# A change to a kernel

A Trainium2 kernel in raw Bass. Each change is traced through the code before it is run; then its result is given, and at the end why.

## The inputs

From the reference program:

~~~python
kernel_name = 'mk_decoder_preln_d2_seqx_r8_7bdd04'
~~~

The reference program's inputs, by name, type and shape:

~~~text
x: float32 [2, 512, 128]
ctx_1024: float32 [2, 154, 128]
L0_attn_w_qkv: float32 [3072, 128]
L0_attn_w_out: float32 [128, 1024]
L0_xattn_Wq: float32 [128, 128]
L0_xattn_bq: float32 [128]
L0_xattn_Wk: float32 [128, 128]
L0_xattn_bk: float32 [128]
L0_xattn_Wv: float32 [128, 128]
L0_xattn_bv: float32 [128]
L0_xattn_Wo: float32 [128, 128]
L0_xattn_bo: float32 [128]
L0_ffn_w_gate: float32 [352, 128]
L0_ffn_w_up: float32 [352, 128]
L0_ffn_w_down: float32 [128, 352]
L1_attn_Wq: float32 [6, 128, 128]
L1_attn_bq: float32 [6, 128]
L1_attn_Wk: float32 [6, 128, 128]
L1_attn_bk: float32 [6, 128]
L1_attn_Wv: float32 [6, 128, 128]
L1_attn_bv: float32 [6, 128]
L1_attn_Wo: float32 [6, 128, 128]
L1_attn_bo: float32 [6, 128]
L1_attn_omega: float32 [6, 8, 8]
L1_attn_g1: float32 [6, 128]
L1_attn_be1: float32 [6, 128]
L1_attn_W1: float32 [6, 128, 512]
L1_attn_bf1: float32 [6, 512]
L1_attn_W2: float32 [6, 512, 128]
L1_attn_bf2: float32 [6, 128]
L1_attn_g2: float32 [6, 128]
L1_attn_be2: float32 [6, 128]
L1_xattn_Wq: float32 [128, 128]
L1_xattn_bq: float32 [128]
L1_xattn_Wk: float32 [128, 128]
L1_xattn_bk: float32 [128]
L1_xattn_Wv: float32 [128, 128]
L1_xattn_bv: float32 [128]
L1_xattn_Wo: float32 [128, 128]
L1_xattn_bo: float32 [128]
L1_ffn_Wqkv: float32 [6, 128, 3072]
L1_ffn_q_scale: float32 [6, 64]
L1_ffn_k_scale: float32 [6, 64]
L1_ffn_Wo: float32 [6, 1024, 128]
L1_ffn_ln_g: float32 [6, 128]
L1_ffn_ln_b: float32 [6, 128]
L1_ffn_W1: float32 [6, 128, 682]
L1_ffn_b1: float32 [6, 682]
L1_ffn_W2: float32 [6, 341, 128]
L1_ffn_b2: float32 [6, 128]
~~~

## The kernel

This version passes the check below. Parts that the changes do not touch are left out, as marked.

~~~python
import math
from contextlib import ExitStack
import concourse.bass as bass
from concourse import mybir
F32 = mybir.dt.float32
BF16 = mybir.dt.bfloat16
I32 = mybir.dt.int32
ALU = mybir.AluOpType
ACT = mybir.ActivationFunctionType
AX = mybir.AxisListType.X
B, T, C = 2, 512, 128
N = B * T
NT = T // 128
S = 154
SH = S // 2
H, D = 16, 64
# ... lines 17 to 23 left out
HS, DS = 16, 8
DFF = 512
LAYERS = 6
# ... lines 27 to 34 left out
    def mark(self, key=None):
        self.n += 1
        if key is not None:
            assert key not in self.seen, key
            self.seen.add(key)
            self.book[key] = self.n
        return self.sem, 1
    def at(self, key):
        return self.sem, self.book.get(key, 1)
def build(nc, A, out, book):
    nc.disable_value_cache = True
    with ExitStack() as c:
# ... lines 47 to 52 left out
        ps = c.enter_context(nc.psum_tensor("ps", [128, 8, 512], F32))
# ... lines 54 to 63 left out
        xn = sb("xn", [128, B, T])
        big = sb("big", [128, 42580])
        class Area:
            def __init__(self, at=0):
                self.at = at
            def __call__(self, *dims):
                n = math.prod(dims)
                v = big[:, self.at:self.at + n]
                self.at += n
                assert self.at <= 42580, self.at
                if len(dims) == 2:
                    return v.rearrange("p (a b) -> p a b", a=dims[0])
                if len(dims) == 3:
                    return v.rearrange("p (a b c) -> p a b c", a=dims[0], b=dims[1])
                return v
        full = [sg(f"full{k}") for k in range(8)]
        free = [sg(f"free{k}") for k in range(8)]
# ... lines 81 to 83 left out
        centred, squared, rooted, normed = sg("centred"), sg("squared"), sg("rooted"), sg("normed")
        x_new = sg("x_new")
        def take(pe, *banks):
            for k in banks:
                t = taken[k]
                if t.n > 0:
                    pe.wait_ge(free[k].sem, t.n)
                t.mark()
# ... lines 92 to 94 left out
        def read(eng, bank, sgn, key):
            eng.wait_ge(*sgn.at(key))
            eng.sem_inc(free[bank].mark()[0], 1)
        def norm_mean_pe(pe, key, b, bank, src, wait=()):
            for w in wait:
                pe.wait_ge(*w)
            take(pe, bank)
            pe.matmul(ps[:, bank, :], mean_m[:, :], src, start=True, stop=True).then_inc(*full[bank].mark((key, b, "mean")))
        def norm_var_pe(pe, key, b, bank):
            pe.wait_ge(*squared.at((key, b)))
            take(pe, bank)
            pe.matmul(ps[:, bank, :], mean_m[:, :], sq[:, b, :], start=True, stop=True).then_inc(*full[bank].mark((key, b, "var")))
        def norm_pe(pe, key, b, bank, src, wait=()):
            norm_mean_pe(pe, key, b, bank, src, wait)
            norm_var_pe(pe, key, b, bank)
        def norm_sub_dve(dve, key, b, bank, src):
            dve.wait_ge(*full[bank].at((key, b, "mean")))
            dve.tensor_tensor(xc[:, b, :], src, ps[:, bank, :], ALU.subtract).then_inc(*centred.mark((key, b)))
            dve.wait_ge(*centred.at((key, b)))
        def norm_mul_dve(dve, key, b, out_=None):
            dve.wait_ge(*rooted.at((key, b)))
            dve.tensor_tensor(xn[:, b, :] if out_ is None else out_, xc[:, b, :], rs[:, b, :], ALU.mult).then_inc(*normed.mark((key, b)))
        def norm_dve(dve, key, b, bank, src, out_=None):
            norm_sub_dve(dve, key, b, bank, src)
            norm_mul_dve(dve, key, b, out_)
        def norm_sq_act(act, key, b, bank):
            act.wait_ge(*centred.at((key, b)))
            act.sem_inc(free[bank].mark()[0], 1)
            act.activation(sq[:, b, :], xc[:, b, :], ACT.Square).then_inc(*squared.mark((key, b)))
        def norm_root_act(act, key, b, bank, eps, scale=1.0):
            act.wait_ge(*full[bank].at((key, b, "var")))
            step(act, act_step, act.activation(rs[:, b, :], ps[:, bank, :], ACT.Ln, bias=eps5[:, eps:eps + 1], scale=scale))
            act.sem_inc(free[bank].mark()[0], 1)
            act.activation(rs[:, b, :], rs[:, b, :], ACT.Exp, scale=-0.5).then_inc(*rooted.mark((key, b)))
        def norm_act(act, key, b, bank, eps, scale=1.0):
# ... lines 130 to 186 left out
        V_BANK, V_PREV, V_LAST = (4, 4, 4, 4, 4, 5, 6, 5), {1: 0, 2: 1, 3: 2, 4: 3, 7: 5}, (4, 6, 7)
# ... lines 188 to 198 left out
        def a_v_pe(pe, key, b, i):
            kv = V_BANK[i]
# ... lines 201 to 204 left out
            hf, t = i // NT, i % NT
# ... lines 206 to 285 left out
        def a_mask_pe(pe, key, b, p, l2):
# ... lines 287 to 294 left out
            else:
                for c_ in range(2):
                    for h in range(2):
                        rows, cs = slice(64 * h, 64 * h + 64), slice(64 * c_, 64 * c_ + 64)
                        pe.matmul(ps[cs, h, 0:4 * KW], identb[rows, rows], band[rows, c_, :], start=True, stop=False,
                                  tile_position=(64 * h, 64 * c_))
# ... lines 301 to 329 left out
        def a_values_pe(pe, key, b, p):
# ... lines 331 to 338 left out
            for j in range(4):
                for c_ in range(2):
                    m = j + 4 * c_
                    vv = V if j % 2 else V2
                    for h in range(2):
                        last = pe.matmul(ps[64 * h:64 * h + 64, 6, 64 * m:64 * m + 64], vv[:, m // 2, 128 * p + 64 * h:128 * p + 64 * h + 64],
                                         PT[:, 2 * (p % 2) + c_, 256 * h + 64 * j:256 * h + 64 * j + 64], start=True, stop=True,
                                         tile_position=(0, 64 * h))
# ... lines 347 to 403 left out
        def a_v_act(act, key, b, i):
            hf, t, kv = i // NT, i % NT, V_BANK[i]
# ... lines 406 to 632 left out
        def v2_sp(sp, key, b, i):
            hf, t = i // NT, i % NT
# ... lines 635 to 639 left out
        def attn_sp(sp, key, b, l2, loads=None):
# ... lines 641 to 663 left out
        cols = lambda b: slice(T * b, T * b + T)
# ... lines 665 to 673 left out
        ctxT = keep(B, S)
        Bw = keep(4, C)
        Bb = keep(4)
        Ew = keep(4, C)
        Eb = keep(4)
        hmask = keep(4)
        rem_in = keep(1)
        ones_m = keep(4, 32)
        ones_r = keep(32)
        sel = keep(4, 128)
# ... lines 684 to 686 left out
        a2 = Area()
        qtB = a2(B, T)
        ktB = a2(B, S)
        vtB = a2(B, 2, C)
        sc_ = a2(TILES, S)
        rem = a2(TILES, S)
        pe_ = a2(TILES, S)
        pr_ = a2(TILES, S)
# ... lines 695 to 705 left out
        qa = a2(1408)
        qu = a2(1408)
# ... lines 708 to 718 stand in the diff
        rd, aT = big[:, 34816:34816 + T], big[:, 34816 + T:34816 + 2 * T]
        q_ready, k_ready, vv_ready = sg("q_ready"), sg("k_ready"), sg("vv_ready")
        picked, b_exp, b_prob, b_turn, b_ctx = sg("picked"), sg("b_exp"), sg("b_prob"), sg("b_turn"), sg("b_ctx")
        b_score, b_top, b_neg, b_inv = sg("b_score"), sg("b_top"), sg("b_neg"), sg("b_inv")
        b_normed = sg("b_normed")
        w_scaled, q4, q4_w, turned4, expg, hgate = sg("w_scaled"), sg("q4"), sg("q4_w"), sg("turned4"), sg("expg"), sg("hgate")
# ... lines 725 to 759 stand in the diff
            pe.matmul(ps[:, bank, :], w, src, start=True, stop=True).then_inc(*full[bank].mark((key, b, "y")))
        def out_dve(dve, key, b, bias, bank):
            dve.wait_ge(*full[bank].at((key, b, "y")))
            dve.scalar_tensor_tensor(x[:, cols(b)], ps[:, bank, :], bias, x[:, cols(b)], ALU.add, ALU.add)\
                .then_inc(*x_new.mark((key, b)))
            read(dve, bank, x_new, (key, b))
        B_SUM, B_DEN, B_Y = (2, 0), (3, 1), (4, 5)
        def b_qkv_pe(pe, b):
            pe.wait_ge(*normed.at(("B1", b)))
            take(pe, 0)
            pe.matmul(ps[:, 0, :], Bw[:, 0, :], xn[:, b, :], start=True, stop=True).then_inc(*full[0].mark(("B", b, "q")))
            take(pe, 1)
            pe.matmul(ps[:, 1, 0:S], Bw[:, 1, :], ctxT[:, b, :], start=True, stop=True).then_inc(*full[1].mark(("B", b, "k")))
            take(pe, 6 + b)
            for hf in range(2):
                last = pe.matmul(ps[0:SH, 6 + b, 128 * hf:128 * hf + 128], ctxT[:, b, SH * hf:SH * hf + SH], Bw[:, 2, :], start=True, stop=True)
            last.then_inc(*full[6 + b].mark(("B", b, "v")))
        def b_score_pe(pe, b):
            pe.wait_ge(*q_ready.at(("B", b)))
            pe.wait_ge(*k_ready.at(("B", b)))
# ... lines 780 to 792 left out
        def b_values_pe(pe, n):
            b, t = n // NT, n % NT
            pe.wait_ge(*b_turn.at(n))
            if t == 0:
                pe.wait_ge(*vv_ready.at(("B", b)))
# ... lines 798 to 1061 left out
        def c_h_dve(dve, b):
            for half in range(2):
# ... lines 1064 to 1068 left out
                dve.tensor_tensor(h_, e_, gate, ALU.mult).then_inc(*h_gated.mark((b, half)))
                dve.wait_ge(*h_gated.at((b, half)))
                for k in gates:
                    dve.sem_inc(free[k].mark()[0], 1)
                for i, k in enumerate(ups):
                    dve.wait_ge(*full[k].at(("C", b, 2 * half + i, 1)))
                dve.tensor_tensor(h_, h_, up, ALU.mult).then_inc(*hgate.mark((b, half)))
                dve.wait_ge(*hgate.at((b, half)))
                for k in ups:
                    dve.sem_inc(free[k].mark()[0], 1)
# ... lines 1079 to 1083 left out
        def c_out_dve(dve, b):
            dve.wait_ge(*full[3].at(("C", b, "y")))
            dve.tensor_tensor(x[:, cols(b)], x[:, cols(b)], ps[:, 3, :], ALU.add).then_inc(*x_new.mark(("C", b)))
            read(dve, 3, x_new, ("C", b))
        def c_dve(dve):
            c_x_dve(dve, 0, lambda: out_dve(dve, "B", 1, Bb[:, 3:4], B_Y[1]))
            norm_dve(dve, "C1", 1, 7, x[:, cols(1)])
# ... lines 1091 to 1096 left out
            norm_sub_dve(dve, "D0", 0, 4, x[:, cols(0)])
            step(dve, dve_step, dve.memset(den_eps, 1e-6))
            dve.wait_ge(d_const, 64)
            d_om_dve(dve, 0)
            c_out_dve(dve, 1)
# ... lines 1102 to 1150 stand in the diff
                for c_ in range(4):
# ... lines 1152 to 1160 stand in the diff
                    last.then_inc(*full[6 + den].mark(("E", b, "o", den)))
                elif den:
                    last.then_inc(*e_used.mark((b, i)))
# ... lines 1164 to 1189 stand in the diff
        def e_act(act):
            for b in range(B):
                act.wait_ge(*full[0].at(("E", b, "max")))
                act.activation(mT, ps[:, 0, :], ACT.Copy, scale=-1.0).then_inc(*e_neg.mark(b))
                read(act, 0, e_neg, b)
                if b == 0:
                    norm_sq_act(act, "E1", 1, 6)
                else:
                    norm_sq_act(act, "F0", 0, 6)
                for i in range(5):
                    if i >= 2:
                        act.wait_ge(*e_used.at((b, i - 2)))
# ... lines 1202 to 1208 stand in the diff
                    if i == 0:
                        if b == 0:
# ... lines 1211 to 1251 stand in the diff
            dve.wait_ge(*normed.at(("F0", 0)))
            shift_dve(dve, 0, (moved, 1))
            f_tab_dve(dve, 0)
            e_divide_dve(dve, 1)
# ... lines 1256 to 1264 stand in the diff
        vv_one = sg("vv_one")
        a4 = Area()
        o = a4(N)
# ... lines 1268 to 1270 left out
        omr = a4(DS)
# ... lines 1272 to 1282 left out
        DW2 = a4(8, C)
# ... lines 1284 to 1286 left out
        VP = HS * (C + DS)
        Qz = Area(10740)(B, 4, T)
# ... lines 1289 to 1296 left out
        rel = Qz
        om_ready, d_q, d_k, d_v, d_sq = sg("om_ready"), sg("d_q"), sg("d_k"), sg("d_v"), sg("d_sq")
        phi, ktok, own_only, state, masked, d_norm = sg("phi"), sg("ktok"), sg("own_only"), sg("state"), sg("masked"), sg("d_norm")
        summed, den_copied = sg("summed"), sg("den_copied")
        affine, relued = sg("affine"), sg("relued")
# ... lines 1302 to 1308 left out
        HALVES = B * LAYERS
# ... lines 1310 to 1351 left out
                          start=False, stop=True, tile_position=(64 * g, 0)).then_inc(*full[k].mark(("D", l, b, "phi", j, g)))
# ... lines 1353 to 1393 left out
        def d_num_pe(pe, l, b, ch):
# ... lines 1395 to 1402 left out
            pe.wait_ge(*masked.at((l, b, ch, 3)))
# ... lines 1404 to 1412 left out
        def d_bias_pe(pe, l, b):
            ff_wait(pe, l)
            pe.wait_ge(*den_copied.at((l, b)))
            pe.matmul(ps[:, 5, 0:2], centre_m[:, :], Db[:, l % 2, 0:6:5], start=True, stop=True).then_inc(*full[5].mark(("D", "bias", l)))
        def d_out_pe(pe, l, c_):
            if B * l + c_ >= 1:
                pe.wait_ge(*rooted.at(("D2", *before(l, c_))))
            else:
                pe.wait_ge(*centred.at(("D0", 1)))
            pe.matmul(ps[:, 4, :], centre_m[:, :], o[:, cols(c_)], start=True, stop=False)
            pe.wait_ge(*wo_centred.at(l))
            pe.wait_ge(*d_norm.at((l, c_)))
            pe.matmul(ps[:, 4, :], DWo[:, l % 2, :], num_a[:, c_, :], start=False, stop=True).then_inc(*full[4].mark(("D", l, c_, "wo")))
        def d_var1_pe(pe, l, c_):
            pe.wait_ge(*squared.at(("D1", l, c_)))
            if c_ == 0:
                pe.wait_ge(*bias_centred.at(l))
            else:
                pe.wait_ge(*den_copied.at((l, c_)))
            pe.matmul(ps[:, 5, :], mean_m[:, :], sq[:, c_, :], start=True, stop=True).then_inc(*full[5].mark(("D1", l, c_, "var")))
        def d_up_pe(pe, l, c_, f_):
            if f_ < 2:
                pe.wait_ge(*affine.at((l, c_)))
            else:
# ... lines 1437 to 1451 stand in the diff
            pe.matmul(ps[:, 4, :], mean_m[:, :], sq[:, c_, :], start=True, stop=True).then_inc(*full[4].mark(("D2", l, c_, "var")))
        def d0_mean_pe(pe):
            pe.wait_ge(*x_new.at(("C", 1)))
            pe.matmul(ps[:, 4, :], mean_m[:, :], x[:, cols(1)], start=True, stop=True).then_inc(*full[4].mark(("D0", 1, "mean")))
# ... lines 1456 to 1461 left out
        def d0_root_act(act):
            act.wait_ge(*full[5].at(("D0", 1, "var")))
            step(act, act_step, act.activation(rs[:, 1, :], ps[:, 5, :], ACT.Ln, bias=eps5[:, 0:1]))
            act.activation(rs[:, 1, :], rs[:, 1, :], ACT.Exp, scale=-0.5).then_inc(*rooted.mark(("D0", 1)))
        def d0_mul_dve(dve):
            norm_mul_dve(dve, "D0", 1, o[:, cols(1)])
            dve.wait_ge(*normed.at(("D0", 1)))
            dve.sem_inc(o_ready, 1)
        def d_pe_half(pe, h):
# ... lines 1471 to 1473 left out
            if tl:
                d_out_pe(pe, *tl)
            else:
                d0_mean_pe(pe)
# ... lines 1478 to 1485 stand in the diff
                d_phi_pe(pe, *hd, 0)
                d_kt_pe(pe, *hd)
            if not tl:
                d0_var_pe(pe)
            if tl:
                d_up_pe(pe, *tl, 0)
# ... lines 1492 to 1499 stand in the diff
            if hd:
                d_state_pe(pe, *hd)
                d_scores_pe(pe, *hd, 1)
            if tl:
                d_down_pe(pe, *tl, hd)
            if hd:
# ... lines 1506 to 1513 stand in the diff
                d_scores_pe(pe, *hd, 3)
                d_num_pe(pe, *hd, 2)
                d_den_pe(pe, *hd)
# ... lines 1517 to 1527 stand in the diff
                act.activation(dsq[:, b, j, :], dq[:, b, j, :], ACT.Square).then_inc(*d_sq.mark((l, b, j)))
        def d_kf_act(act, l, b):
            for g in range(2):
                k = phi_bank[1][g]
                act.wait_ge(*full[k].at(("D", l, b, "phi", 1, g)))
                act.activation(Kf[b][:, g, :], ps[:, k, :], ACT.Exp, bias=eps5[:, 2:3]).then_inc(*phi.mark((l, b, 1, g)))
        def d_qz_act(act, l, b, g, odd):
# ... lines 1535 to 1537 left out
            ins = act.activation(Qz[:, b, 2 * g + odd, :], ps[:, k, :], ACT.Exp, bias=eps5[:, 4 + odd:5 + odd])
            if odd:
                ins.then_inc(*phi.mark((l, b, 0, g)))
        def d_kt_act(act, l, b):
            for g in range(2):
                act.wait_ge(*full[6 + g].at(("D", l, b, "kt", g)))
                act.activation(Kt[:, 3 * b:3 * b + 3, 128 * g:128 * g + 128], ps[:, 6 + g, 0:384].rearrange("p (a c) -> p a c", a=3),
                               ACT.Copy).then_inc(*ktok.mark((l, b, g)))
        def d_den_act(act, l, b):
            act.wait_ge(*full[5].at(("D", l, b, "den")))
            act.activation(recd[:, b, :], ps[:, 5, :], ACT.Ln, bias=den_eps).then_inc(*den_copied.mark((l, b)))
            act.wait_ge(*den_copied.at((l, b)))
            act.activation(recd[:, b, :], recd[:, b, :], ACT.Exp, scale=-1.0).then_inc(*d_inverted.mark((l, b)))
        def d_sq_norm_act(act, key, l, c_):
            act.wait_ge(*centred.at((key, l, c_)))
            act.activation(sq[:, c_, :], xc[:, c_, :], ACT.Square).then_inc(*squared.mark((key, l, c_)))
        def d_rsqrt_act(act, key, l, c_, bank):
            act.wait_ge(*full[bank].at((key, l, c_, "var")))
            step(act, act_step, act.activation(rs[:, c_, :], ps[:, bank, :], ACT.Ln, bias=eps5[:, 0:1]))
            act.activation(rs[:, c_, :], rs[:, c_, :], ACT.Exp, scale=-0.5).then_inc(*rooted.mark((key, l, c_)))
        def d_h1_act(act, l, c_):
            ff_wait(act, l)
            act.wait_ge(*normed.at(("D1", l, c_)))
            act.activation(h1[:, c_, :], xn[:, c_, :], ACT.Identity, bias=Db[:, l % 2, 2:3], scale=Db[:, l % 2, 1:2]).then_inc(*affine.mark((l, c_)))
        def d_o_act(act, l, c_):
            act.wait_ge(*normed.at(("D2", l, c_)))
            act.activation(o[:, cols(c_)], xn[:, c_, :], ACT.Identity, bias=Db[:, l % 2, 4:5], scale=Db[:, l % 2, 3:4]).then_inc(o_ready, 1)
        def d_relu_act(act, l, c_, f_):
            k = 4 + f_ % 2
            act.wait_ge(*full[k].at(("D", l, c_, "f", f_)))
            act.activation(rel[:, c_, f_, :], ps[:, k, :], ACT.Relu, bias=Db[:, l % 2, 6 + f_:7 + f_]).then_inc(*relued.mark((l, c_, f_)))
        def d_act_half(act, h):
# ... lines 1570 to 1572 left out
            if tl:
                d_sq_norm_act(act, "D1", *tl)
# ... lines 1575 to 1577 left out
                d_kf_act(act, *hd)
            if tl:
# ... lines 1580 to 1587 stand in the diff
                d_qz_act(act, *hd, 0, 1)
                d_qz_act(act, *hd, 1, 0)
# ... lines 1590 to 1592 left out
            if tl:
                d_relu_act(act, *tl, 0)
# ... lines 1595 to 1617 stand in the diff
                dve.tensor_scalar(dq[:, b, j, :], ps[:, qk_bank[j], :], DS ** -0.25, Dqk[:, 2 + j:3 + j], ALU.mult, ALU.add).then_inc(*done.mark((l, b)))
        def d_v_dve(dve, l, b):
            dve.wait_ge(d_zero, 16 * B * NT)
            dve.wait_ge(*full[2].at(("D", l, b, "v")))
            dve.tensor_tensor(Vz[:, NT * b:NT * b + NT, :].rearrange("p t (h w) -> p t h w", h=HS)[:, :, :, 0:DS],
                              ps[:, 2, :].rearrange("p (t h d) -> p t h d", t=NT, d=DS),
                              bv.rearrange("p (h d) -> p h d", d=DS).unsqueeze(1).to_broadcast([128, NT, HS, DS]),
                              ALU.add).then_inc(*d_v.mark((l, b)))
        def d_scan_dve(dve, l, b, g):
# ... lines 1627 to 1629 left out
            step(dve, dve_step, dve.tensor_tensor_scan(dsq[:, b, 1 - g, :], Kf[b][:, g, :], Kf[b][:, g, :], 0.0, ALU.add, ALU.max))
        def d_sum_dve(dve, l, b, g):
            dve.wait_ge(*q_full.at((l, b, g)))
            ins = dve.tensor_tensor(dsq[:, b, 1 - g, :], dsq[:, b, 1 - g, :], Qf[:, b, g, :], ALU.mult)
            if g == 1:
                ins.then_inc(*summed.mark((l, b)))
        def d_state_dve(dve, l, b):
            dve.wait_ge(*full[7].at(("D", l, b, "st")))
            dve.tensor_tensor(st[:, 3 * b:3 * b + 3, :].rearrange("p c (g d) -> p (c g) d", g=2), ps[:, 7, 0:384].rearrange("p (c d) -> p c d", d=64),
                              own.unsqueeze(1).to_broadcast([128, 6, 64]), ALU.mult).then_inc(*own_only.mark((l, b)))
            dve.wait_ge(*own_only.at((l, b)))
            dve.sem_inc(state.mark((l, b, 0))[0], 1)
            for ch in range(1, 3):
                dve.tensor_tensor(st[:, 3 * b + ch, :], st[:, 3 * b + ch - 1, :], st[:, 3 * b + ch, :], ALU.add).then_inc(*state.mark((l, b, ch)))
                dve.wait_ge(*state.at((l, b, ch)))
        def d_mask_dve(dve, l, b, ch):
# ... lines 1646 to 1649 left out
            for r in range(4):
                dve.wait_ge(*full[r].at(("D", l, b, ch, r)))
                dve.tensor_tensor(sT[:, ch % 2, r, :].rearrange("p (g i) -> p g i", g=4), ps[:, r, :].rearrange("p (g i) -> p g i", g=4),
                                  tri.unsqueeze(1).to_broadcast([128, 4, 128]), ALU.mult).then_inc(*masked.mark((l, b, ch, r)))
        def d_a_dve(dve, l, c_):
            dve.wait_ge(*full[6].at(("D", l, c_, "num", NT - 1)))
            dve.wait_ge(*d_inverted.at((l, c_)))
            dve.tensor_tensor(num_a[:, c_, :], ps[:, 6, :], recd[:, c_, :], ALU.mult).then_inc(*d_norm.mark((l, c_)))
        def d_centre_dve(dve, key, l, c_, bank, done, w):
            dve.wait_ge(*full[bank].at(("D", l, c_, done)))
            dve.tensor_scalar(xc[:, c_, :], ps[:, bank, :], Dbc[:, l % 2, w:w + 1], None, ALU.add).then_inc(*centred.mark((key, l, c_)))
        def d_wo_dve(dve, l):
# ... lines 1662 to 1665 left out
            step(dve, dve_step, dve.tensor_scalar(Dmean, Dmean, 1.0 / C, None, ALU.mult))
            dve.tensor_scalar(Wl, Wl, Dmean[:, 4:5], None, ALU.subtract).then_inc(*wo_centred.mark(l))
            dve.tensor_tensor(W2l, W2l, Dmean[:, 0:4].unsqueeze(2).to_broadcast([128, 4, C]), ALU.subtract).then_inc(*w2_centred.mark(l))
        def d_bias_dve(dve, l):
            dve.wait_ge(*full[5].at(("D", "bias", l)))
            dve.tensor_copy(Dbc[:, l % 2, :], ps[:, 5, 0:2]).then_inc(*bias_centred.mark(l))
            dve.wait_ge(*bias_centred.at(l))
        def d_om_dve(dve, l):
# ... lines 1674 to 1676 left out
            step(dve, dve_step, dve.tensor_scalar(Dqk[:, 2:4], Dqk[:, 0:2], DS ** -0.25, None, ALU.mult))
            dve.tensor_tensor(Om.rearrange("p (a d) -> p a d", d=DS), OmS.rearrange("p (a d) -> p a d", d=DS),
                              omr.unsqueeze(1).to_broadcast([128, 2 * HS, DS]), ALU.mult).then_inc(*om_ready.mark(l))
        def d_scale_norm_dve(dve, key, l, c_):
            dve.wait_ge(*rooted.at((key, l, c_)))
            dve.tensor_tensor(xn[:, c_, :], xc[:, c_, :], rs[:, c_, :], ALU.mult).then_inc(*normed.mark((key, l, c_)))
        def d_sum_x_dve(dve, b):
            o_wait(dve, LAYERS, b)
            dve.tensor_tensor(x[:, cols(b)], x[:, cols(b)], o[:, cols(b)], ALU.add).then_inc(*x_new.mark(("D", b)))
        def d_dve_half(dve, h):
            hd, tl = head_of(h), tail_of(h)
            if tl:
# ... lines 1689 to 1698 stand in the diff
                d_centre_dve(dve, "D1", *tl, 4, "wo", 0)
            if not tl:
                norm_sub_dve(dve, "D0", 1, 4, x[:, cols(1)])
            if hd:
                d_v_dve(dve, *hd)
                if hd[1] == 0:
                    d_wo_dve(dve, hd[0])
# ... lines 1706 to 1713 stand in the diff
                if not tl:
                    d0_mul_dve(dve)
# ... lines 1716 to 1718 left out
                d_sum_dve(dve, *hd, 1)
            if tl:
# ... lines 1721 to 1728 stand in the diff
                d_mask_dve(dve, *hd, 3)
                if hd[1] == 1 and hd[0] + 1 < LAYERS:
                    d_om_dve(dve, hd[0] + 1)
        def d_pool(pool):
            for h in range(HALVES):
                l, b = head_of(h)
# ... lines 1735 to 1744 stand in the diff
            rows = slice(128 * l, 128 * l + 128)
            for dst, src in ((Dw.rearrange("p a b -> p (a b)"), A["D_w"][rows, 0:3 * C]), (Dqk[:, 0:2], A["D_qk"][rows, :]), (omr, A["D_om"][rows, :]),
                             (bv, A["D_bv"][rows, :])):
                sp.dma_start(dst, src).then_inc(qkv_in, 16)
        def ff_weights_d(sp, l):
            rows, i = slice(128 * l, 128 * l + 128), l % 2
            for dst, src in ((DWo[:, i, :], A["D_w"][rows, 3 * C:4 * C]), (Db[:, i, :], A["D_b"][rows, :]), (DW1[:, i, :], A["D_w1"][rows, :]),
                             (DW2[:, 4 * i:4 * i + 4, :].rearrange("p a b -> p (a b)"), A["D_w2"][rows, :])):
                sp.dma_start(dst, src).then_inc(ff_in[i], 16)
        def d_sp(sp):
            sp.wait_ge(*x_new.at(("A", 1)))
            for n in range(B * NT):
                sp.dma_start(Vz[:, n, :], A["zero"]).then_inc(d_zero, 16)
            sp.wait_ge(*x_new.at(("B", 1)))
# ... lines 1759 to 1765 left out
            for l in range(LAYERS - 1):
# ... lines 1767 to 1869 left out
        def f_tab_act(act, l, i):
            act.wait_ge(scl_in, 16 * (l + 1))
            act.wait_ge(*k_part.at((("F", l - 1), B - 1, NP - 1, 1)))
            for j in (2 * i, 2 * i + 1):
                ins = act.activation(tab[:, j, :], tab0[:, j, :], ACT.Copy, scale=scl[:, i:i + 1])
# ... lines 1875 to 1904 left out
            dve.tensor_tensor(x[:, cols(1)], ps[:, 6, :], frs, ALU.mult).then_inc(*normed.mark(("F0", 1)))
# ... lines 1906 to 1924 left out
        def f_tab_dve(dve, l):
            dve.wait_ge(scl_in, 16 * (l + 1))
            dve.wait_ge(f_const, 80)
            for j in range(4):
                ins = dve.tensor_scalar(tab[:, j, :], tab0[:, j, :], scl[:, j // 2:j // 2 + 1], None, ALU.mult)
# ... lines 1930 to 2074 left out
def more(a, f, np):
# ... lines 2076 to 2083 left out
    a["ones_m"] = np.tile(np.arange(32) // DS == np.arange(4)[:, None], (128, 1, 1)).astype(np.float32)
# ... lines 2085 to 2087 left out
    for j, n in enumerate(("gate", "up")):
        for ch in range(3):
            part = f("L0_ffn_w_" + n)[128 * ch:128 * ch + 128]
# ... lines 2091 to 2096 left out
    rows = lambda v: v.reshape(-1, v.shape[-1])
# ... lines 2098 to 2118 left out
    def parts(v):
# ... lines 2120 to 2130 left out
def kernel(**inp):
# ... lines 2132 to 2150 left out
    part = np.arange(128) % 32 // 8
# ... lines 2152 to 2183 left out
~~~

## The check

Each version is built for the chip and then run in the instruction-level simulator with its race detector on. The run must end, and the outputs must be finite and agree with the reference within bounds. A version can fail by a data race, a semaphore race, a deadlock, NaN or inf, wrong values, a read of memory that it has not written, or a refusal by the build. The simulator fills memory that was never written with NaN and refuses most reads of bytes that still belong to an earlier tile.

## Change 1, to the kernel above

~~~diff
--- before.py
+++ after.py
@@ -708,11 +708,12 @@
         qb = a2(2, 88)
         eg = a2(NT, I0)
         a3 = Area(24576)
-        qt = a3(T)
-        kt = a3(S)
-        VE = a3(4, 160)
-        VR = a3(4, 32)
-        KB = a3(4, S)
+        a5 = Area(4096)
+        qtE = [a(T) for a in (a3, a5)]
+        ktE = [a(S) for a in (a3, a5)]
+        VE = [a(4, 160) for a in (a3, a5)]
+        VR = [a(4, 32) for a in (a3, a5)]
+        KB = [a(4, S) for a in (a3, a5)]
         PT_ = a3(8, T)
         mx = a3(NT, 128)
         mT = a3(T)
@@ -725,35 +726,36 @@
         h_gated, sil_step, pool_step = sg("h_gated"), sg("sil_step"), sg("pool_step")
         kb_ready, e_max, e_neg, e_exp, e_used = sg("kb_ready"), sg("e_max"), sg("e_neg"), sg("e_exp"), sg("e_used")
         e_inv, e_norm = sg("e_inv"), sg("e_norm")
-        def qkv_pe(pe, key, b, w):
-            pe.wait_ge(*normed.at((key + "1", b)))
-            take(pe, 0)
-            pe.matmul(ps[:, 0, :], w[:, 0, :], xn[:, b, :], start=True, stop=True).then_inc(*full[0].mark((key, b, "q")))
+        def e_kv_pe(pe, b):
             take(pe, 1)
-            pe.matmul(ps[:, 1, 0:S], w[:, 1, :], ctxT[:, b, :], start=True, stop=True).then_inc(*full[1].mark((key, b, "k")))
+            pe.matmul(ps[:, 1, 0:S], Ew[:, 1, :], ctxT[:, b, :], start=True, stop=True)
+            pe.matmul(ps[:, 1, 256:384], ctxT[:, b, 0:128], Ew[:, 2, :], start=True, stop=True)
+            for i in range(4):
+                last = pe.matmul(ps[32 * i:32 * i + 32, 1, 384:512], ctxT[:, b, S - 32:S], Ew[:, 2, :],
+                                 start=True, stop=True, tile_position=(0, 32 * i))
+            last.then_inc(*full[1].mark(("E", b, "kv")))
+        def e_q_pe(pe, b):
+            pe.wait_ge(*normed.at(("E1", b)))
             take(pe, 2)
-            pe.matmul(ps[:, 2, 0:128], ctxT[:, b, 0:128], w[:, 2, :], start=True, stop=True)
-            for i in range(4):
-                last = pe.matmul(ps[32 * i:32 * i + 32, 2, 128:256], ctxT[:, b, S - 32:S], w[:, 2, :],
-                                 start=True, stop=True, tile_position=(0, 32 * i))
-            last.then_inc(*full[2].mark((key, b, "v")))
-        def qkv_act(act, key, b, bias):
-            act.wait_ge(*full[0].at((key, b, "q")))
-            act.activation(qt, ps[:, 0, :], ACT.Identity, bias=bias[:, 0:1]).then_inc(*q_ready.mark((key, b)))
-            read(act, 0, q_ready, (key, b))
-            act.wait_ge(*full[1].at((key, b, "k")))
-            act.activation(kt, ps[:, 1, 0:S], ACT.Identity, bias=bias[:, 1:2]).then_inc(*k_ready.mark((key, b)))
-            read(act, 1, k_ready, (key, b))
-            act.wait_ge(*full[2].at((key, b, "v")))
-            act.activation(VE.rearrange("p c (i w) -> p c i w", w=40)[:, :, :, 0:DS],
-                           ps[:, 2, 0:128].rearrange("p (c i d) -> p c i d", c=4, i=4), ACT.Copy)
+            pe.matmul(ps[:, 2, :], Ew[:, 0, :], xn[:, b, :], start=True, stop=True).then_inc(*full[2].mark(("E", b, "q")))
+        def e_k_act(act, b):
+            act.wait_ge(*full[1].at(("E", b, "kv")))
+            act.activation(ktE[b], ps[:, 1, 0:S], ACT.Identity, bias=Eb[:, 1:2]).then_inc(*k_ready.mark(("E", b)))
+        def e_q_act(act, b):
+            act.wait_ge(*full[2].at(("E", b, "q")))
+            act.activation(qtE[b], ps[:, 2, :], ACT.Identity, bias=Eb[:, 0:1]).then_inc(*q_ready.mark(("E", b)))
+            read(act, 2, q_ready, ("E", b))
+        def e_v_act(act, b):
+            act.wait_ge(*vv_one.at(("zero", b)))
+            act.activation(VE[b].rearrange("p c (i w) -> p c i w", w=40)[:, :, :, 0:DS],
+                           ps[:, 1, 256:384].rearrange("p (c i d) -> p c i d", c=4, i=4), ACT.Copy)
             for i in range(4):
                 rows = slice(32 * i, 32 * i + 32)
-                ins = act.activation(VR[rows, :, DS * i:DS * i + DS],
-                                     ps[rows, 2, 128:256].rearrange("p (c w) -> p c w", c=4)[:, :, DS * i:DS * i + DS],
+                ins = act.activation(VR[b][rows, :, DS * i:DS * i + DS],
+                                     ps[rows, 1, 384:512].rearrange("p (c w) -> p c w", c=4)[:, :, DS * i:DS * i + DS],
                                      ACT.Copy, scale=rem_in[rows, 0:1])
-            ins.then_inc(*vv_ready.mark((key, b)))
-            read(act, 2, vv_ready, (key, b))
+            ins.then_inc(*vv_ready.mark(("E", b)))
+            read(act, 1, vv_ready, ("E", b))
         def out_pe(pe, key, b, w, src, wait, bank):
             pe.wait_ge(*wait)
             take(pe, bank)
@@ -1102,49 +1104,53 @@
             norm_mul_dve(dve, "D0", 0, o[:, cols(0)])
             dve.wait_ge(*normed.at(("D0", 0)))
             dve.sem_inc(o_ready, 1)
-        E_OUT = (3, 5)
-        def e_max_pe(pe, b):
+        E_OUT = (5, 5)
+        def e_max_pe(pe, b, u):
+            t, j, hf = u // 4, u // 2 % 2, u % 2
+            if u == 0:
+                pe.wait_ge(*q_ready.at(("E", b)))
+                pe.wait_ge(*kb_ready.at(b))
+            if u < 2:
+                take(pe, 2 * hf, 2 * hf + 1)
+            else:
+                pe.wait_ge(*e_max.at((b, u - 2)))
+            for r in (2 * hf, 2 * hf + 1):
+                rows = slice(32 * r, 32 * r + 32)
+                last = pe.matmul(ps[:, r, 0:2 * S], qtE[b][rows, 128 * t:128 * t + 128],
+                                 KB[b][rows, 2 * j:2 * j + 2, :].rearrange("p a b -> p (a b)"),
+                                 start=True, stop=True, tile_position=(32 * r, 0))
+            last.then_inc(*full[2 * hf + 1].mark(("E", b, "u", u)))
+        def e_turn_pe(pe, b):
             for t in range(NT):
-                if (b, t) == (1, 1):
-                    e_y_pe(pe, 0)
-                for j in range(2):
-                    for r in range(4):
-                        take(pe, 4 * j + r)
-                    for r in range(4):
-                        rows = slice(32 * r, 32 * r + 32)
-                        last = pe.matmul(ps[:, 4 * j + r, 0:2 * S], qt[rows, 128 * t:128 * t + 128],
-                                         KB[rows, 2 * j:2 * j + 2, :].rearrange("p a b -> p (a b)"),
-                                         start=True, stop=True, tile_position=(32 * r, 0))
-                    last.then_inc(*full[4 * j + 3].mark(("E", b, t, j)))
-            for t in range(NT):
-                pe.wait_ge(*e_max.at((b, t, 1)))
+                pe.wait_ge(*e_max.at((b, 4 * t + 3)))
                 if t == 0:
                     take(pe, 0)
                 last = pe.transpose(ps[:, 0, 128 * t:128 * t + 128], mx[:, t, :], ident[:, :])
             last.then_inc(*full[0].mark(("E", b, "max")))
-        def e_bank(i, c_):
-            return (1 + 4 * i + c_) % 6
+        def e_bank(b, i, c_):
+            return (1 + 4 * i + c_ + (2 if b == 0 and i >= 3 else 0)) % 6
         def e_score_pe(pe, b, i):
             for c_ in range(4):
-                take(pe, e_bank(i, c_))
+                take(pe, e_bank(b, i, c_))
             for add in range(2):
                 if add and i == 0:
                     pe.wait_ge(*e_neg.at(b))
-                mov = mT if add else qt
+                mov = mT if add else qtE[b]
                 for part in range(1 if i < 4 else 4):
                     for c_ in range(4):
-                        rows, k = slice(32 * c_, 32 * c_ + 32), e_bank(i, c_)
+                        rows, k = slice(32 * c_, 32 * c_ + 32), e_bank(b, i, c_)
                         if i < 4:
-                            w = sel[rows, i, :] if add else KB[rows, i, 0:128]
+                            w = sel[rows, i, :] if add else KB[b][rows, i, 0:128]
                             last = pe.matmul(ps[:, k, :], w, mov[rows, :], start=not add, stop=bool(add), tile_position=(32 * c_, 0))
                         else:
-                            w = sel[rows, part, 0:32] if add else KB[rows, part, S - 32:S]
+                            w = sel[rows, part, 0:32] if add else KB[b][rows, part, S - 32:S]
                             last = pe.matmul(ps[32 * part:32 * part + 32, k, :], w, mov[rows, :], start=not add, stop=bool(add),
                                              tile_position=(32 * c_, 32 * part))
                         if add and part == (0 if i < 4 else 3):
                             last.then_inc(*full[k].mark(("E", b, "s", i, c_)))
         def e_out_pe(pe, b, i):
             if i == 0:
+                pe.wait_ge(*vv_ready.at(("E", b)))
                 take(pe, 6)
                 take(pe, 7)
             for den in range(2):
@@ -1152,9 +1158,9 @@
                     if not den:
                         pe.wait_ge(*e_exp.at((b, i, c_)))
                     if i < 4:
-                        w = ones_m[:, i, :] if den else VE[:, c_, 32 * i:32 * i + 32]
+                        w = ones_m[:, i, :] if den else VE[b][:, c_, 32 * i:32 * i + 32]
                     else:
-                        w = ones_r if den else VR[:, c_, :]
+                        w = ones_r if den else VR[b][:, c_, :]
                     last = pe.matmul(ps[32 * c_:32 * c_ + 32, 6 + den, :], w, PT_[:, 4 * (i % 2) + c_, :],
                                      start=i == 0, stop=i == 4, tile_position=(0, 32 * c_))
                 if i == 4:
@@ -1164,26 +1170,33 @@
         def e_y_pe(pe, b):
             out_pe(pe, "E", b, Ew[:, 3, :], aT, b_ctx.at(("E", b)), E_OUT[b])
         def e_pe(pe):
-            for b in range(B):
-                pe.wait_ge(*q_ready.at(("E", b)))
-                pe.wait_ge(*kb_ready.at(b))
-                e_max_pe(pe, b)
-                if b == 0:
-                    norm_mean_pe(pe, "E1", 1, 6, x[:, cols(1)], (x_new.at(("D", 1)),))
-                else:
-                    norm_mean_pe(pe, "F0", 0, 6, x[:, cols(0)], (x_new.at(("E", 0)),))
-                pe.wait_ge(*vv_ready.at(("E", b)))
-                e_score_pe(pe, b, 0)
-                if b == 0:
-                    norm_var_pe(pe, "E1", 1, 7)
-                else:
-                    norm_var_pe(pe, "F0", 0, 7)
-                for i in range(5):
-                    if i < 4:
-                        e_score_pe(pe, b, i + 1)
-                    e_out_pe(pe, b, i)
-                if b == 0:
-                    qkv_pe(pe, "E", 1, Ew)
+            e_turn_pe(pe, 0)
+            norm_mean_pe(pe, "E1", 1, 6, x[:, cols(1)], (x_new.at(("D", 1)),))
+            e_score_pe(pe, 0, 0)
+            norm_var_pe(pe, "E1", 1, 7)
+            e_score_pe(pe, 0, 1)
+            e_out_pe(pe, 0, 0)
+            e_score_pe(pe, 0, 2)
+            e_out_pe(pe, 0, 1)
+            e_kv_pe(pe, 1)
+            e_q_pe(pe, 1)
+            e_score_pe(pe, 0, 3)
+            e_out_pe(pe, 0, 2)
+            e_score_pe(pe, 0, 4)
+            e_out_pe(pe, 0, 3)
+            e_out_pe(pe, 0, 4)
+            for u in range(4 * NT):
+                if u == 8:
+                    e_y_pe(pe, 0)
+                e_max_pe(pe, 1, u)
+            e_turn_pe(pe, 1)
+            norm_mean_pe(pe, "F0", 0, 6, x[:, cols(0)], (x_new.at(("E", 0)),))
+            e_score_pe(pe, 1, 0)
+            norm_var_pe(pe, "F0", 0, 7)
+            for i in range(5):
+                if i < 4:
+                    e_score_pe(pe, 1, i + 1)
+                e_out_pe(pe, 1, i)
         def e_bias_act(act, b):
             act.wait_ge(*e_norm.at(b))
             act.activation(aT, aT, ACT.Identity, bias=Eb[:, 2:3]).then_inc(*b_ctx.mark(("E", b)))
@@ -1202,7 +1215,7 @@
                     elif b > 0 and i == 0:
                         act.wait_ge(*full[7].at(("E", b - 1, "o", 1)))
                     for c_ in range(4):
-                        k = e_bank(i, c_)
+                        k = e_bank(b, i, c_)
                         act.wait_ge(*full[k].at(("E", b, "s", i, c_)))
                         act.activation(PT_[:, 4 * (i % 2) + c_, :], ps[:, k, :], ACT.Exp, scale=DS ** -0.5).then_inc(*e_exp.mark((b, i, c_)))
                         read(act, k, e_exp, (b, i, c_))
@@ -1211,41 +1224,42 @@
                             norm_root_act(act, "E1", 1, 7, 0)
                         else:
                             norm_root_act(act, "F0", 0, 7, 0)
+                    if (b, i) == (0, 2):
+                        e_k_act(act, 1)
+                        e_q_act(act, 1)
+                        e_v_act(act, 1)
                 act.wait_ge(*full[7].at(("E", b, "o", 1)))
                 step(act, act_step, act.activation(rd, ps[:, 7, :], ACT.Ln))
                 act.sem_inc(free[7].mark()[0], 1)
                 act.activation(rd, rd, ACT.Exp, scale=-1.0).then_inc(*e_inv.mark(b))
                 if b == 0:
-                    qkv_act(act, "E", 1, Eb)
                     e_bias_act(act, 0)
         def e_kb_dve(dve, b):
             dve.wait_ge(*k_ready.at(("E", b)))
-            dve.tensor_tensor(KB, kt.unsqueeze(1).to_broadcast([128, 4, S]), hmask.unsqueeze(2).to_broadcast([128, 4, S]), ALU.mult)\
+            dve.tensor_tensor(KB[b], ktE[b].unsqueeze(1).to_broadcast([128, 4, S]), hmask.unsqueeze(2).to_broadcast([128, 4, S]), ALU.mult)\
                 .then_inc(*kb_ready.mark(b))
-        def e_max_dve(dve, b):
-            for t in range(NT):
-                for j in range(2):
-                    dve.wait_ge(*full[4 * j + 3].at(("E", b, t, j)))
-                    dve.tensor_reduce(mx[:, t, :].rearrange("p (r i) -> p r i", r=4)[:, :, 2 * j:2 * j + 2],
-                                      ps[:, 4 * j:4 * j + 4, 0:2 * S].rearrange("p r (i k) -> p r i k", i=2), AX, ALU.max)\
-                        .then_inc(*e_max.mark((b, t, j)))
-                    dve.wait_ge(*e_max.at((b, t, j)))
-                    for r in range(4):
-                        dve.sem_inc(free[4 * j + r].mark()[0], 1)
-                if (b, t) == (1, 0):
-                    out_dve(dve, "E", 0, Eb[:, 3:4], E_OUT[0])
+        def e_max_dve(dve, b, u):
+            t, j, hf = u // 4, u // 2 % 2, u % 2
+            dve.wait_ge(*full[2 * hf + 1].at(("E", b, "u", u)))
+            dve.tensor_reduce(mx[:, t, :].rearrange("p (r i) -> p r i", r=4)[:, 2 * hf:2 * hf + 2, 2 * j:2 * j + 2],
+                              ps[:, 2 * hf:2 * hf + 2, 0:2 * S].rearrange("p r (i k) -> p r i k", i=2), AX, ALU.max).then_inc(*e_max.mark((b, u)))
+            if u >= 4 * NT - 2:
+                for r in (2 * hf, 2 * hf + 1):
+                    read(dve, r, e_max, (b, u))
         def e_divide_dve(dve, b):
             dve.wait_ge(*e_inv.at(b))
             dve.wait_ge(*full[6].at(("E", b, "o", 0)))
             dve.tensor_tensor(aT, ps[:, 6, :], rd, ALU.mult).then_inc(*e_norm.mark(b))
             read(dve, 6, e_norm, b)
         def e_dve(dve):
-            dve.wait_ge(*vv_one.at("zero"))
-            e_max_dve(dve, 0)
             norm_dve(dve, "E1", 1, 6, x[:, cols(1)])
-            e_divide_dve(dve, 0)
             e_kb_dve(dve, 1)
-            e_max_dve(dve, 1)
+            for u in range(4 * NT):
+                if u == 4:
+                    e_divide_dve(dve, 0)
+                if u == 10:
+                    out_dve(dve, "E", 0, Eb[:, 3:4], E_OUT[0])
+                e_max_dve(dve, 1, u)
             norm_sub_dve(dve, "F0", 0, 6, x[:, cols(0)])
             aside_dve(dve, 0)
             norm_mul_dve(dve, "F0", 0, x[:, cols(0)])
@@ -1256,9 +1270,12 @@
         def e_pool(pool):
             pool.wait_ge(*x_new.at(("D", 0)))
             pool.memset(mx, 0.0)
-            pool.memset(VE, 0.0)
-            pool.memset(VR, 0.0).then_inc(*vv_one.mark("zero"))
+            pool.memset(VE[0], 0.0)
+            pool.memset(VR[0], 0.0).then_inc(*vv_one.mark(("zero", 0)))
             pool.wait_ge(*x_new.at(("D", 1)))
+            pool.memset(VE[1], 0.0)
+            pool.memset(VR[1], 0.0).then_inc(*vv_one.mark(("zero", 1)))
+            pool.wait_ge(*vv_one.at(("zero", 1)))
             step(pool, pool_step, pool.memset(xsh[64:128, :, 0:1], 0.0))
             pool.memset(P, 0.0)
             pool.memset(V2, 0.0).then_inc(*zeroed.mark("F"))
@@ -1437,15 +1454,18 @@
                 pe.wait_ge(*relued.at((l, c_, f_ - 2)))
             k = 4 + f_ % 2
             pe.matmul(ps[:, k, :], DW1[:, l % 2, 128 * f_:128 * f_ + 128], h1[:, c_, :], start=True, stop=True).then_inc(*full[k].mark(("D", l, c_, "f", f_)))
-        def d_down_pe(pe, l, c_, nxt):
+        def d_down_part_pe(pe, l, c_, f_):
+            pe.wait_ge(*relued.at((l, c_, f_)))
+            last = pe.matmul(ps[:, 7, :], DW2[:, 4 * (l % 2) + f_, :], rel[:, c_, f_, :], start=False, stop=f_ == 3)
+            if f_ == 3:
+                last.then_inc(*full[7].mark(("D", l, c_, "f2")))
+        def d_down_pe(pe, l, c_, nxt, parts=range(4)):
             if nxt:
                 pe.wait_ge(*own_only.at(nxt))
             pe.matmul(ps[:, 7, :], centre_m[:, :], h1[:, c_, :], start=True, stop=False)
             pe.wait_ge(*w2_centred.at(l))
-            for f_ in range(4):
-                pe.wait_ge(*relued.at((l, c_, f_)))
-                last = pe.matmul(ps[:, 7, :], DW2[:, 4 * (l % 2) + f_, :], rel[:, c_, f_, :], start=False, stop=f_ == 3)
-            last.then_inc(*full[7].mark(("D", l, c_, "f2")))
+            for f_ in parts:
+                d_down_part_pe(pe, l, c_, f_)
         def d_var2_pe(pe, l, c_):
             pe.wait_ge(*squared.at(("D2", l, c_)))
             pe.wait_ge(*relued.at((l, c_, 2)))
@@ -1478,8 +1498,6 @@
             if hd:
                 d_v_pe(pe, *hd)
                 d_phi_pe(pe, *hd, 1)
-            else:
-                norm_mean_pe(pe, "E1", 0, 0, x[:, cols(0)], (x_new.at(("D", 0)),))
             if tl:
                 d_var1_pe(pe, *tl)
             if hd:
@@ -1492,8 +1510,6 @@
                 d_up_pe(pe, *tl, 1)
             if hd:
                 d_scores_pe(pe, *hd, 0)
-            else:
-                norm_var_pe(pe, "E1", 0, 0)
             if tl:
                 d_up_pe(pe, *tl, 2)
                 d_up_pe(pe, *tl, 3)
@@ -1506,8 +1522,6 @@
                 d_num_pe(pe, *hd, 0)
                 d_scores_pe(pe, *hd, 2)
                 d_num_pe(pe, *hd, 1)
-            else:
-                qkv_pe(pe, "E", 0, Ew)
             if tl:
                 d_var2_pe(pe, *tl)
             if hd:
@@ -1517,11 +1531,35 @@
                 d_num_pe(pe, *hd, 3)
                 if hd[1] == 0:
                     d_bias_pe(pe, *hd)
+        def d_last_pe(pe, l, c_):
+            norm_mean_pe(pe, "E1", 0, 0, x[:, cols(0)], (x_new.at(("D", 0)),))
+            e_kv_pe(pe, 0)
+            d_out_pe(pe, l, c_)
+            norm_var_pe(pe, "E1", 0, 0)
+            d_var1_pe(pe, l, c_)
+            e_q_pe(pe, 0)
+            e_max_pe(pe, 0, 0)
+            e_max_pe(pe, 0, 1)
+            for f_ in range(4):
+                d_up_pe(pe, l, c_, f_)
+                if f_ > 0:
+                    e_max_pe(pe, 0, 1 + f_)
+            e_max_pe(pe, 0, 5)
+            d_down_pe(pe, l, c_, None, range(1))
+            for f_ in range(1, 4):
+                e_max_pe(pe, 0, 5 + f_)
+                d_down_part_pe(pe, l, c_, f_)
+            for u in range(9, 13):
+                e_max_pe(pe, 0, u)
+            d_var2_pe(pe, l, c_)
+            for u in range(13, 16):
+                e_max_pe(pe, 0, u)
         def d_pe(pe):
             pe.wait_ge(d_const, 64)
             take(pe, *range(8))
-            for h in range(HALVES + 1):
+            for h in range(HALVES):
                 d_pe_half(pe, h)
+            d_last_pe(pe, LAYERS - 1, B - 1)
         def d_sq_act(act, l, b):
             for j, done in ((1, d_k), (0, d_q)):
                 act.wait_ge(*done.at((l, b)))
@@ -1580,8 +1618,6 @@
                 d_rsqrt_act(act, "D1", *tl, 5)
             if hd:
                 d_qz_act(act, *hd, 0, 0)
-            else:
-                norm_sq_act(act, "E1", 0, 0)
             if tl:
                 d_h1_act(act, *tl)
             if hd:
@@ -1595,23 +1631,33 @@
                 d_relu_act(act, *tl, 1)
             if hd:
                 d_kt_act(act, *hd)
-            else:
-                norm_root_act(act, "E1", 0, 0, 0)
             if tl:
                 d_relu_act(act, *tl, 2)
                 d_relu_act(act, *tl, 3)
-            if not hd:
-                act.wait_ge(*vv_one.at("zero"))
-                qkv_act(act, "E", 0, Eb)
             if tl:
                 d_sq_norm_act(act, "D2", *tl)
                 d_rsqrt_act(act, "D2", *tl, 4)
                 d_o_act(act, *tl)
             if hd:
                 d_den_act(act, *hd)
+        def d_last_act(act, l, c_):
+            norm_sq_act(act, "E1", 0, 0)
+            e_k_act(act, 0)
+            e_v_act(act, 0)
+            d_sq_norm_act(act, "D1", l, c_)
+            norm_root_act(act, "E1", 0, 0, 0)
+            d_rsqrt_act(act, "D1", l, c_, 5)
+            e_q_act(act, 0)
+            d_h1_act(act, l, c_)
+            for f_ in range(4):
+                d_relu_act(act, l, c_, f_)
+            d_sq_norm_act(act, "D2", l, c_)
+            d_rsqrt_act(act, "D2", l, c_, 4)
+            d_o_act(act, l, c_)
         def d_act(act):
-            for h in range(HALVES + 1):
+            for h in range(HALVES):
                 d_act_half(act, h)
+            d_last_act(act, LAYERS - 1, B - 1)
         def d_qk_dve(dve, l, b):
             for j, done in ((1, d_k), (0, d_q)):
                 dve.wait_ge(*full[qk_bank[j]].at(("D", l, b, "qk", j)))
@@ -1689,10 +1735,6 @@
                 d_a_dve(dve, *tl)
             if hd:
                 d_qk_dve(dve, *hd)
-            else:
-                for k in range(4):
-                    dve.sem_inc(free[k].mark()[0], 1)
-                d_sum_x_dve(dve, 0)
             if tl:
                 if tl[1] == 0:
                     d_bias_dve(dve, tl[0])
@@ -1706,8 +1748,6 @@
                 d_scan_dve(dve, *hd, 0)
             if tl:
                 d_scale_norm_dve(dve, "D1", *tl)
-            if not hd:
-                norm_dve(dve, "E1", 0, 0, x[:, cols(0)])
             if hd:
                 d_scan_dve(dve, *hd, 1)
                 d_mask_dve(dve, *hd, 0)
@@ -1721,8 +1761,6 @@
                 d_centre_dve(dve, "D2", *tl, 7, "f2", 1)
             if hd:
                 d_mask_dve(dve, *hd, 2)
-            else:
-                e_kb_dve(dve, 0)
             if tl:
                 d_scale_norm_dve(dve, "D2", *tl)
             if hd:
@@ -1735,10 +1773,29 @@
                 for g in range(2):
                     pool.wait_ge(*phi.at((l, b, 0, g)))
                     pool.tensor_tensor(Qf[:, b, g, :], Qz[:, b, 2 * g, :], Qz[:, b, 2 * g + 1, :], ALU.add).then_inc(*q_full.mark((l, b, g)))
+        def d_last_dve(dve, l, c_):
+            d_sum_x_dve(dve, 0)
+            dve.wait_ge(*masked.at((l, c_, NT - 1, 3)))
+            for k in range(4):
+                dve.sem_inc(free[k].mark()[0], 1)
+            d_a_dve(dve, l, c_)
+            norm_sub_dve(dve, "E1", 0, 0, x[:, cols(0)])
+            d_centre_dve(dve, "D1", l, c_, 4, "wo", 0)
+            e_kb_dve(dve, 0)
+            norm_mul_dve(dve, "E1", 0)
+            d_scale_norm_dve(dve, "D1", l, c_)
+            dve.wait_ge(*vv_one.at(("zero", 0)))
+            for u in range(10):
+                e_max_dve(dve, 0, u)
+            d_centre_dve(dve, "D2", l, c_, 7, "f2", 1)
+            for u in range(10, 16):
+                e_max_dve(dve, 0, u)
+            d_scale_norm_dve(dve, "D2", l, c_)
+            d_sum_x_dve(dve, 1)
         def d_dve(dve):
-            for h in range(HALVES + 1):
+            for h in range(HALVES):
                 d_dve_half(dve, h)
-            d_sum_x_dve(dve, 1)
+            d_last_dve(dve, LAYERS - 1, B - 1)
             for k in range(4, 8):
                 dve.sem_inc(free[k].mark()[0], 1)
         def qkv_weights(sp, l):
~~~

### Trace

1. Hunks in order.
 - Areas: `qt, kt, VE, VR, KB` become pairs, one set from `a3` (24576) and one from `a5` (4096).
 - `qkv_pe/qkv_act` split into `e_kv_*` (bank 1: k 0:154, v 256:384, remainder 384:512), `e_q_*` (bank 2), `e_v_act`.
 - `e_max` runs in 16 units `u` on banks 0,1 / 2,3; new `e_turn_pe`; `E_OUT[0]` 3→5; `e_bank` takes `b`.
 - `e_pe`, `e_act`, `e_dve` reordered; batch 1's projections move inside batch 0's score loop.
 - `e_pool`: second VE/VR memset, key `("zero", b)`.
 - `d_down_pe` split; `else` branches of the D halves removed.
 - `d_last_pe/act/dve` replace half 12. `d_sum_x_dve(dve, 0)` now comes first.

2. Addresses. `a3` gives qt 24576, kt 25088, VE 25242, VR 25882, KB 26010, PT_ 26626, mx 30722..31234: unchanged. `a5` covers 4096 + 512+154+640+128+616 = 6146. Its VE/VR memsets follow `x_new.at(("D", 1))`, and the PE reaches `e_kv_pe(pe, 1)` after that same wait in `norm_mean_pe`. The D users are finished; what F preloads there is left out.

3. Do bank 1's several `start=True` groups damage each other? Columns or partitions are disjoint and nothing accumulates across groups. The Trainium skill says `first_mm` clears bits, not data. Act reads only after the last matmul's `full[1]`. Closed.

4. Bank counts in the last D part. Bank 0 is taken by D, E1 mean, E1 var, u=0, turn; the frees are DVE, `norm_sq_act`, `norm_root_act`, `read` at u=14. Bank 1: D, kv, u=0; freed by DVE, then `e_v_act`. Bank 2: D, q, u=1; freed by DVE, `e_q_act`. Bank 3: D, u=1. All match.

5. Deadlock in D's end? DVE does u 0..9, then `d_centre_dve` on "f2". The PE issues part 3 after u=8 and needs only e_max 6 for that. u=12 needs e_max 10, which follows the centre step. `d_var2_pe` needs act's square of D2, which needs that centre step. Act's order (E1 square, k, v, D1 square, E1 root, D1 root, q, h1, relus) finds each PE producer ahead of its consumer. No cycle.

6. Unit buffers: u=2 waits `e_max.at((b, 0))` before rewriting banks 0,1; a middle unit u=9 waits 7; u=15 waits 13. The reduce for u=5 (t=1, j=0, hf=1) writes r 2:4, i 0:2 from banks 2,3, shape [128,2,2]. Four units fill four rows by four columns, as before. Different row tiles stay in different banks.

7. Batch 0 scores: banks 1-4; 5,0,1,2; 3,4,5,0; then kv in 1, q in 2; i=3 with +2 gives 3,4,5,0; i=4 gives 1,2,3,4. i=4's banks 1,2 are freed by `e_v_act` and `e_q_act`, which act issues after i=2's exps and before i=3's. Their PE work precedes score 3. Unit 0 of batch 1 takes 0 (freed by i=3) and 1 (i=4). y takes 5 (i=3 c=2). Closed.

8. Cross waits for batch 1: DVE divides at u=4, after `e_inv(0)`. Act's bias follows, the PE's y precedes u=8, and DVE's `out_dve` is at u=10. mx is rewritten only after the PE's unit for batch 1, which the PE issues after the turn of batch 0; matmuls complete in order. Closed.

9. Removed order around `x_new(("D", 0))`. Before, half 12 on DVE ran `d_a_dve(dve, *tl)` first, which waits `full[6].at(("D", l, c_, "num", NT - 1))`, and only later `d_sum_x_dve(dve, 0)`. So `x_new(D,0)` implied that all of (5,1)'s value matmuls had finished. Now `d_sum_x_dve` precedes both `dve.wait_ge(*masked...)` and `d_a_dve`. What else hangs on `x_new(D,0)`? `e_pool`: `pool.wait_ge(*x_new.at(("D", 0)))`, then memsets of mx, VE[0], VR[0].

10. Where is the PE at that moment? `d_sum_x_dve(0)` needs o of (5,0) and follows DVE's mask 3 of (5,1). That mask needs the PE's scores 3. The printed PE order is `d_scores_pe 3`, `d_num_pe 2`, `d_den_pe`, later `d_num_pe 3`. num 3 also needs `masked (…,3,3)` itself. So `x_new(D,0)` can be reached while num 2 and num 3 are unfinished, and no printed wait on Pool covers them.

11. Does the memset hit what those matmuls read? Vz has B·NT = 8 tiles of VP = 16·136 = 2176, so 17408 columns if 32-bit. As its own tensor beside `big` (42580·4 = 170320 bytes) it would add 69632 bytes and exceed about 208 KiB, so it should lie in `big`. Qz/rel occupies 10740..14836 live in every layer; Vz cannot fit below it. Its start is then between 14836 and 42580−17408 = 25172, so it covers 25172..32244 wherever it lies. mx (30722..31234) and VE (25242..) are inside it.

12. Which tiles? Batch 1 has tiles 4..7, starting 8704 into Vz. mx touches batch 1 for any start below 31234−8704 = 22530, most of the possible range. For example, a start at 17408 would end at 34816, exactly where `rd` begins; mx would fall at offset 13314, tile 6, which is chunk 2 of batch 1. Vz's own line is left out, so the placement is an inference.

13. Other early writers in `a3`: kt, KB and qt follow `centred (E1,0)`, which is after `d_a_dve`, hence after num. Only the Pool memsets lost the order.

14. Weighing. Banks, semaphores and cycles close. The open place is Pool's memset of mx (and perhaps VE) against the PE's reads of Vz in num 2/3 of (5,1): the ordering through `d_a_dve` is gone, and the sizes put mx inside Vz. A race detector would report it irrespective of timing. If Vz sits at the top of `big`, only dead batch 0 tiles are hit and the version passes. The forecast is a data race, with moderate confidence.

Verdict before the run: it fails with a data race (chance of passing: 42 in 100).

### Result

The version passed the check. It also gave the right result on a Trainium2 chip.

## Why change 1 passed

A near version failed with a data race:

~~~text
PsumBankConflict: PSUM bank conflict (core 0): Activation READ(ps) and the earlier PE WRITE(ps) both use PSUM bank 1, partitions 0-31, and nothing orders them: the earlier instruction is PE instruction #2761 and engine Activation is only synchronized with PE instructions through #2760.
Prior Instruction I-4780 :  PE Matmult out=[dt.float32@ps_set+768:[[4096, 128], [1, 128]]] in=[dt.float32@fix_set+1080:[[3400, 128], [1, 128]], dt.float32@fix_set:[[3400, 128], [1, 128]]] start_tensor_calc=True stop_tensor_calc=True tile_size=(128, 128) tile_position=(0, 0) 
[cut]
~~~

From that version to this one:

~~~diff
--- before.py
+++ after.py
@@ -729,10 +729,10 @@
         def e_kv_pe(pe, b):
             take(pe, 1)
-            pe.matmul(ps[:, 1, 0:S], Ew[:, 1, :], ctxT[:, b, :], start=True, stop=True).then_inc(*full[1].mark(("E", b, "k")))
+            pe.matmul(ps[:, 1, 0:S], Ew[:, 1, :], ctxT[:, b, :], start=True, stop=True)
             pe.matmul(ps[:, 1, 256:384], ctxT[:, b, 0:128], Ew[:, 2, :], start=True, stop=True)
             for i in range(4):
                 last = pe.matmul(ps[32 * i:32 * i + 32, 1, 384:512], ctxT[:, b, S - 32:S], Ew[:, 2, :],
                                  start=True, stop=True, tile_position=(0, 32 * i))
-            last.then_inc(*full[1].mark(("E", b, "v")))
+            last.then_inc(*full[1].mark(("E", b, "kv")))
         def e_q_pe(pe, b):
             pe.wait_ge(*normed.at(("E1", b)))
@@ -740,5 +740,5 @@
             pe.matmul(ps[:, 2, :], Ew[:, 0, :], xn[:, b, :], start=True, stop=True).then_inc(*full[2].mark(("E", b, "q")))
         def e_k_act(act, b):
-            act.wait_ge(*full[1].at(("E", b, "k")))
+            act.wait_ge(*full[1].at(("E", b, "kv")))
             act.activation(ktE[b], ps[:, 1, 0:S], ACT.Identity, bias=Eb[:, 1:2]).then_inc(*k_ready.mark(("E", b)))
         def e_q_act(act, b):
@@ -748,5 +748,4 @@
         def e_v_act(act, b):
             act.wait_ge(*vv_one.at(("zero", b)))
-            act.wait_ge(*full[1].at(("E", b, "v")))
             act.activation(VE[b].rearrange("p c (i w) -> p c i w", w=40)[:, :, :, 0:DS],
                            ps[:, 1, 256:384].rearrange("p (c i d) -> p c i d", c=4, i=4), ACT.Copy)
@@ -1277,4 +1276,5 @@
             pool.memset(VE[1], 0.0)
             pool.memset(VR[1], 0.0).then_inc(*vv_one.mark(("zero", 1)))
+            pool.wait_ge(*vv_one.at(("zero", 1)))
             step(pool, pool_step, pool.memset(xsh[64:128, :, 0:1], 0.0))
             pool.memset(P, 0.0)
@@ -1644,4 +1644,5 @@
             norm_sq_act(act, "E1", 0, 0)
             e_k_act(act, 0)
+            e_v_act(act, 0)
             d_sq_norm_act(act, "D1", l, c_)
             norm_root_act(act, "E1", 0, 0, 0)
@@ -1651,5 +1652,4 @@
             for f_ in range(4):
                 d_relu_act(act, l, c_, f_)
-            e_v_act(act, 0)
             d_sq_norm_act(act, "D2", l, c_)
             d_rsqrt_act(act, "D2", l, c_, 4)
~~~

The easiest place to break is bank 1 in `e_kv_pe`. It holds k in columns 0:154, v in 256:384 and the remainder rows in 384:512, all written by PE and read by Activation.

The rule is in the Trainium skill's PSUM page: two engines may not use one bank and quadrant at once, even at disjoint columns. The message applies the same rule.

In the near version the k matmul had its own increment, and `e_k_act` waited on `("E", b, "k")`. Activation could then read k while PE wrote v. The named write, `ps_set+768`, is 512 + 256: the first v matmul, `ps[:, 1, 256:384]`. PE #2761 is that write, while Activation is ordered only through #2760. The printed part of the message does not name the reading instruction. By elimination it is the k activation, because the near version's `e_v_act` waited on `("E", b, "v")`.

Here the only increment is `last.then_inc(*full[1].mark(("E", b, "kv")))`, after all six matmuls, and `e_k_act` waits for it. `e_v_act` has no wait on PE of its own, but it follows `e_k_act` on the Activation queue in `d_last_act` and at `(0, 2)` in `e_act`. `read(act, 1, vv_ready, ("E", b))` then frees the bank once, matching the single `take(pe, 1)`.

The simulator and the chip both passed.

The trace in hindsight. Step 12 went wrong: "mx touches batch 1 for any start below 31234−8704 = 22530, most of the possible range". The bound itself is right on its assumptions; the fault is that a span of possible addresses was turned into a likelihood, and step 14 forecast from it.

A printed number offered another start. `a3 = Area(24576)` plus 17408 columns is 41984, inside 42580. Batch 1's tiles would then begin at 33280, above the end of mT at 31746, so `VE[0]`, `VR[0]` and `mx` would cover only batch 0's tiles. Batch 0's values are finished before `x_new.at(("D", 0))`, because that sum needs the output of (5,0). This layout would fit the pass, but its line is not printed. Step 14 itself named the case and still ranked the race above it.

The lost order in steps 9 and 10 is real in the printed lines, yet no race was reported, so the claimed overlap is not supported.

Step 3 closed bank 1 on the correct line, but did not say that `e_v_act` depends on coming after `e_k_act`.

To carry over. When several matmul results are packed into one PSUM bank and quadrant, check that the reader waits for the last matmul into that bank and quadrant, not only for the one that made its own columns, or that PE waits for the reader before it writes there again. In SBUF a lost ordering between compute instructions of two engines, as here Pool's memsets and the PE's matmuls, is a race only once the two accesses are shown to share bytes; in PSUM it is enough that two engines share a bank and quadrant.
